# Setup phase of the graph-attention kernel: activation-table preloads, interleaving of score dot products with low parts of h, and the handover into the main loop

A Trainium2 kernel in raw Bass, reviewed for correctness before it was run.

## The reference

~~~python
import numpy as np
import jax
import jax.numpy as jnp
def _softmax(x, axis=-1):
    return jax.nn.softmax(x, axis=axis)
def _gelu(x):
    return jax.nn.gelu(x, approximate=True)
def _silu(x):
    return jax.nn.silu(x)
def _sigmoid(x):
    return jax.nn.sigmoid(x)
def _layernorm(x, axis=-1, eps=1e-05):
    m = jnp.mean(x, axis=axis, keepdims=True)
    v = jnp.var(x, axis=axis, keepdims=True)
    return (x - m) / jnp.sqrt(v + eps)
def _scatter_add(tgt, idx, src, axis=0):
    return tgt.at[idx].add(src)
def _segment_sum(src, seg, n):
    return jax.ops.segment_sum(src, seg, n)
kernel_name = 'mk_adj_resnorm_d1_adj_r2_f9843b'
def setup_inputs(seed: int=0):
    np.random.seed(seed)
    _w = jnp.asarray
    def _rec_inputs():
        import jax
        import jax.numpy as jnp
        _gk = jax.random.key(seed)
        x = -0.0002928 + 1 * jax.random.normal(jax.random.fold_in(_gk, 1), (8192, 256), jnp.float32)
        _a = jax.random.bernoulli(jax.random.fold_in(_gk, 2), 0.000976562, (8192, 8192))
        _a = jnp.logical_or(_a, jnp.swapaxes(_a, -1, -2))
        _a = jnp.logical_or(_a, jnp.eye(8192, dtype=bool))
        adj = _a.astype(jnp.int32)
        return (x, adj)
    x, adj = _rec_inputs()
    def _L0_gnn_setup():
        import jax, jax.numpy as jnp
        import numpy as np
        N = 4096
        IN_F = 256
        OUT_F = 256
        ALPHA = 0.2
        NEG_INF = -9000000000000000.0
        key = jax.random.key(seed)
        k1, k2, k3, k4, k5 = jax.random.split(key, 5)
        x = jax.random.normal(k1, (N, IN_F), dtype=jnp.float32)
        adj = jax.random.randint(k2, (N, N), 0, 2, dtype=jnp.int32)
        W = jax.random.normal(k3, (OUT_F, IN_F), dtype=jnp.float32) / np.sqrt(IN_F)
        a1 = jax.random.normal(k4, (OUT_F,), dtype=jnp.float32) / np.sqrt(2 * OUT_F)
        a2 = jax.random.normal(k5, (OUT_F,), dtype=jnp.float32) / np.sqrt(2 * OUT_F)
        return {'x': x, 'adj': adj, 'W': W, 'a1': a1, 'a2': a2}
    _L0_gnn_all = _L0_gnn_setup()
    _L0_gnn_in = {k: v for k, v in _L0_gnn_all.items() if k in ('W', 'a1', 'a2')}
    del _L0_gnn_all
    return {'x': x, 'adj': adj, 'L0_gnn_W': _L0_gnn_in['W'], 'L0_gnn_a1': _L0_gnn_in['a1'], 'L0_gnn_a2': _L0_gnn_in['a2']}
def reference(x, adj, L0_gnn_W, L0_gnn_a1, L0_gnn_a2):
    import jax
    import jax.numpy as jnp
    def _L0_gnn_ref(x, adj, W, a1, a2):
        import jax, jax.numpy as jnp
        import numpy as np
        N = 4096
        IN_F = 256
        OUT_F = 256
        ALPHA = 0.2
        NEG_INF = -9000000000000000.0
        h = x @ W.T
        src = h @ a1
        dst = h @ a2
        e = jax.nn.leaky_relu(src[:, None] + dst[None, :], negative_slope=ALPHA)
        e = jnp.where(adj == 0, jnp.float32(NEG_INF), e)
        attention = jax.nn.softmax(e, axis=1)
        h_prime = attention @ h
        return h_prime
    x = _layernorm(x + _L0_gnn_ref(x, adj, L0_gnn_W, L0_gnn_a1, L0_gnn_a2), axis=-1)
    return x
_drawn_inputs = setup_inputs
def setup_inputs(seed=0):
    import zlib
    import numpy as np
    out = dict(_drawn_inputs(seed))
    spreads = {}
    factors = {}
    for name, (base, spread) in spreads.items():
        noise = np.random.default_rng([zlib.crc32(name.encode()), seed]).standard_normal(out[name].shape)
        drawn = base * np.exp(spread * noise) if base else spread * noise
        out[name] = jnp.asarray(drawn.astype(out[name].dtype))
    for name, factor in factors.items():
        out[name] = (out[name] * factor).astype(out[name].dtype)
    return out
~~~

## The kernel before

This version passed the check below.

~~~python
from contextlib import ExitStack
import concourse.bass as bass
from concourse import mybir
F32 = mybir.dt.float32
F32R = mybir.dt.float32r
BF16 = mybir.dt.bfloat16
I32 = mybir.dt.int32
ALU = mybir.AluOpType
ACT = mybir.ActivationFunctionType
AX = mybir.AxisListType
P = 128
N = 8192
F = 256
SLOPE = 0.2
EPS = 1e-5
SAFE = 30.0
LOWEST = -3.0e38
HIGHEST_EXPONENT = 60.0
TILES = 4
ROWS = TILES * P
CHUNKS = N // ROWS
BLOCKS = N // P
PAIRS = BLOCKS // 2
RING = 4
BODY = 8
BODIES = PAIRS // BODY
SLOTS = 4
COLS = N // (BODIES * SLOTS)
TOTAL = CHUNKS * BODIES
FA = F + 2
LEAD = 4
POOL_LO = (1,3,5,7)
VEC_LO = tuple(k for k in range(BODY) if k not in POOL_LO)
CREDIT = RING
LO_CREDIT = BODY
assert BODY - 1 in POOL_LO and LEAD == RING
def gat_kernel(nc, x, adj, W, a1, a2, out):
    rows_dram = nc.dram_tensor("rows_scratch", (2, N), F32, kind="Internal").ap()
    dst_dram = nc.dram_tensor("dst_scratch", (N,), F32, kind="Internal").ap()
    adj_v = adj.rearrange("(c t p) (q n) -> c q p t n", c=CHUNKS, t=TILES, p=P, n=COLS)
    x_v = x.rearrange("(c t p) f -> c p t f", c=CHUNKS, t=TILES, p=P)
    out_v = out.rearrange("(c t p) f -> c p t f", c=CHUNKS, t=TILES, p=P)
    PIECE = ROWS
    PIECES = N // PIECE
    adj_rows_v = adj.rearrange("(t p) (q n) -> t q p n", p=P, n=PIECE)
    with ExitStack() as ctx:
        def sb(name, shape, dt):
            return ctx.enter_context(nc.sbuf_tensor(name, shape, dt))
        def sem(name):
            return ctx.enter_context(nc.semaphore(name))
        h_hi = sb("h_hi", [P, BLOCKS, FA], F32R)
        h_lo = sb("h_lo", [P, BLOCKS, F], F32R)
        adj_sb = sb("adj_sb", [P, SLOTS, TILES, COLS], BF16)
        w_hi = sb("w_hi", [P, RING, 2 * ROWS], F32R)
        w_lo = sb("w_lo", [P, RING, 2 * ROWS], F32R)
        weights = sb("weights", [P, RING, 2 * ROWS], F32)
        rows = sb("rows", [P, 2, ROWS], F32)
        xres = sb("xres", [P, TILES, F], F32)
        acc_sb = sb("acc_sb", [P, TILES, FA], F32)
        hsum = sb("hsum", [P, F], F32)
        ident_bf = sb("ident_bf", [P, P], BF16)
        src_dst = sb("src_dst", [P, 2, BLOCKS], F32)
        d_b = sb("d_b", [P, 2, BLOCKS], F32)
        top = sb("top", [P, 4], F32)
        top_all = sb("top_all", [P, 4], F32)
        shift = sb("shift", [P, 4], F32)
        unsafe = sb("unsafe", [P, 1], I32)
        row_stat = sb("row_stat", [P, 4, TILES], F32)
        bn = sb("bn", [P, TILES, 6], F32)
        mean_var = sb("mean_var", [P, TILES, 2], F32)
        w_t = acc_sb[:, 0:2, 0:F]
        w_in = acc_sb[:, 2:4, 0:F]
        u_rows = acc_sb[:, 2:4, 0:F]
        ident_f = xres[:, 0, 0:P]
        ab_t = xres[:, 1, 0:P]
        ab = xres[:, 2, 0:P]
        a12 = xres[:, 3, 0:4].rearrange("p (o a) -> p o a", o=2)
        square = [xres[:, n, P:2 * P] for n in range(4)]
        x_sum = rows[:, :, :].rearrange("p a n -> p (a n)")
        x2 = [adj_sb[:, s, :, :].rearrange("p t n -> p (t n)").bitcast(F32) for s in range(SLOTS)]
        sd_new = bn[:, :, :].rearrange("p t n -> p (t n)")[:, 0:2 * TILES]
        t_ps = ctx.enter_context(nc.psum_tensor("t_ps", [P, RING, 512], F32))
        acc = ctx.enter_context(nc.psum_tensor("acc", [P, TILES, 512], F32))
        mask_t = t_ps[:, :, :].bitcast(BF16)
        wa_loaded = sem("wa_loaded")
        ident_step = sem("ident_step")
        ident_ready = sem("ident_ready")
        w_turned = sem("w_turned")
        wt_ready = sem("wt_ready")
        x_loaded = [sem(f"x_loaded{i}") for i in range(2)]
        x_turned = sem("x_turned")
        xt_ready = sem("xt_ready")
        h_ready = sem("h_ready")
        h_hi_ready = sem("h_hi_ready")
        h_lo_ready = sem("h_lo_ready")
        squares_ready = sem("squares_ready")
        x2_loaded = [sem(f"x2_loaded{i}") for i in range(SLOTS)]
        x_summed = sem("x_summed")
        sd_dots = sem("sd_dots")
        sd_ready = sem("sd_ready")
        x_sum_turned = sem("x_sum_turned")
        x_sum_ready = sem("x_sum_ready")
        setup_step = sem("setup_step")
        general_step = sem("general_step")
        piece_step = sem("piece_step")
        exponent_step = sem("exponent_step")
        norm_step = sem("norm_step")
        norm_end_step = sem("norm_end_step")
        waited = sem("waited")
        top_ready = sem("top_ready")
        top_all_ready = sem("top_all_ready")
        flag_ready = sem("flag_ready")
        ab_ready = sem("ab_ready")
        db_ready = sem("db_ready")
        ab_turned = sem("ab_turned")
        abt_ready = sem("abt_ready")
        rows_written = sem("rows_written")
        hsum_done = sem("hsum_done")
        hsum_ready = sem("hsum_ready")
        dst_written = sem("dst_written")
        piece_loaded = sem("piece_loaded")
        piece_used = sem("piece_used")
        exponent_ready = sem("exponent_ready")
        adj_loaded = [sem(f"adj_loaded{i}") for i in range(SLOTS)]
        rows_loaded = sem("rows_loaded")
        mask_ready = sem("mask_ready")
        bare_ready = sem("bare_ready")
        weights_ready = sem("weights_ready")
        hi_ready = sem("hi_ready")
        lo_vec = sem("lo_vec")
        lo_pool = sem("lo_pool")
        pair_done = sem("pair_done")
        acc_done = sem("acc_done")
        acc_free = sem("acc_free")
        acc_used = sem("acc_used")
        xres_loaded = sem("xres_loaded")
        var_ready = sem("var_ready")
        std_ready = sem("std_ready")
        out_ready = sem("out_ready")
        out_written = sem("out_written")
        def low_part_count(k):
            made, s = (POOL_LO, lo_pool) if k % BODY in POOL_LO else (VEC_LO, lo_vec)
            return s, len(made), made.index(k % BODY) + 1 + len(made) * (k // BODY)
        def wait_low_part(eng, turn, k):
            s, per_turn, rank = low_part_count(k)
            eng.wait_ge(s, turn * per_turn + (LO_CREDIT + rank))
        def chain(eng, step, start):
            made = [0]
            def link(instruction):
                made[0] += 1
                instruction.then_inc(step, 1)
                eng.wait_ge(step, start + made[0])
            return link
        block = ctx.enter_context(nc.Block())
        @block.sync
        def _(sp):
            sp.dma_start(w_in, W.rearrange("(o p) k -> p o k", p=P)).then_inc(wa_loaded, 16)
            with nc.allow_non_contiguous_dma(reason="256 words each"):
                sp.dma_start(a12[:, :, 0], a1.rearrange("(o p) -> p o", p=P)).then_inc(wa_loaded, 16)
                sp.dma_start(a12[:, :, 1], a2.rearrange("(o p) -> p o", p=P)).then_inc(wa_loaded, 16)
            for g in range(2):
                sp.dma_start(weights[:, g, :].rearrange("p (t f) -> p t f", t=TILES),
                             x_v[g]).then_inc(x_loaded[g], 16)
            with sp.Fori(0, CHUNKS // 2 - 1) as u:
                for g in range(2):
                    sp.wait_ge(x_turned, u * 2 + (g + 1))
                    sp.dma_start(weights[:, g, :].rearrange("p (t f) -> p t f", t=TILES),
                                 x_v[u * 2 + (g + 2)]).then_inc(x_loaded[g], 16)
            sp.wait_ge(abt_ready, 1)
            sp.dma_start(rows_dram.rearrange("a (t p) -> (a t) p", p=P), ab_t).then_inc(rows_written, 16)
            sp.wait_ge(rows_written, 16)
            def load_rows(chunk):
                for a in range(2):
                    src = rows_dram[a:a + 1, bass.ds(chunk * ROWS, ROWS)]
                    sp.dma_start(rows[:, a, :], src.to_broadcast([P, ROWS])).then_inc(rows_loaded, 16)
            load_rows(0)
            sp.wait_ge(x_turned, CHUNKS)
            sp.dma_start(xres[:, :, :], x_v[0]).then_inc(xres_loaded, 16)
            def serve(c, more):
                sp.wait_ge(bare_ready, c * PAIRS + PAIRS)
                load_rows(c + 1 if more else 0)
                sp.wait_ge(out_ready, c + 1)
                sp.dma_start(out_v[c], xres[:, :, :]).then_inc(out_written, 16)
                sp.wait_ge(out_written, c * 16 + 16)
                if more:
                    sp.dma_start(xres[:, :, :], x_v[c + 1]).then_inc(xres_loaded, 16)
            with sp.Fori(0, CHUNKS - 1) as c:
                serve(c, True)
            serve(CHUNKS - 1, False)
        @block.gpsimd
        def _(pool):
            nc.gpsimd.memset(ident_bf[:, :], 0.0).then_inc(ident_step, 1)
            nc.gpsimd.memset(ident_f, 0.0).then_inc(ident_step, 1)
            pool.wait_ge(ident_step, 2)
            for m in (ident_bf[:, :], ident_f):
                nc.gpsimd.affine_select(out=m, in_=m, compare_op=ALU.not_equal, fill=1.0, base=0,
                                        pattern=[[-1, P]], channel_multiplier=1).then_inc(ident_ready, 1)
            nc.gpsimd.memset(x_sum, 0.0).then_inc(x_summed, 1)
            def load_x2(g, s):
                pool.dma_start(x2[s].rearrange("p (t f) -> p t f", t=TILES), x_v[g]).then_inc(x2_loaded[s], 16)
            def add_x2(u, s):
                pool.wait_ge(x2_loaded[s], u * 16 + 16)
                pool.wait_ge(x_summed, u * SLOTS + (s + 1))
                nc.gpsimd.tensor_tensor(x_sum, x_sum, x2[s], ALU.add).then_inc(x_summed, 1)
            for s in range(SLOTS):
                load_x2(s, s)
            with pool.Fori(0, CHUNKS // SLOTS - 1) as u:
                for s in range(SLOTS):
                    add_x2(u, s)
                    pool.wait_ge(sd_dots, u * SLOTS + (s + 1))
                    pool.wait_ge(x_summed, u * SLOTS + (s + 2))
                    load_x2(u * SLOTS + (s + SLOTS), s)
            for s in range(SLOTS):
                add_x2(CHUNKS // SLOTS - 1, s)
                pool.wait_ge(sd_dots, CHUNKS - SLOTS + s + 1)
                pool.wait_ge(x_summed, CHUNKS - SLOTS + s + 2)
                pool.dma_start(adj_sb[:, s, :, :], adj_v[0, s]).then_inc(adj_loaded[s], 16)
            pool.wait_ge(top_ready, 1)
            nc.gpsimd.partition_all_reduce(top_all[:, :], top[:, :], P,
                                           bass.bass_isa.ReduceOp.max).then_inc(top_all_ready, 1)
            pool.sem_inc(lo_pool, LO_CREDIT)
            def turn(t, refill):
                for k in range(BODY):
                    if k in POOL_LO:
                        pool.wait_ge(hi_ready, t * BODY + (CREDIT + k + 1))
                        pool.wait_ge(pair_done, t * BODY + (CREDIT + k + 1 - RING))
                        nc.gpsimd.tensor_tensor(w_lo[:, k % RING, :], weights[:, k % RING, :],
                                                w_hi[:, k % RING, :].bitcast(F32),
                                                ALU.subtract).then_inc(lo_pool, 1)
                    if k % 2 == 0:
                        continue
                    if refill:
                        nxt = t + 1
                        pool.wait_ge(mask_ready, t * BODY + (k + 1))
                        pool.dma_start(adj_sb[:, k // 2, :, :],
                                       adj_v[nxt // BODIES, (nxt % BODIES) * SLOTS + k // 2]
                                       ).then_inc(adj_loaded[k // 2], 16)
                    elif k < LEAD:
                        pool.wait_ge(mask_ready, t * BODY + (k + 1))
                        pool.dma_start(adj_sb[:, k // 2, 0, 0:P],
                                       adj_v[0, k // 2][:, 0, 0:P]).then_inc(adj_loaded[k // 2], 16)
            with pool.Fori(0, TOTAL - 1) as t:
                turn(t, True)
            turn(TOTAL - 1, False)
        def act_setup(act, u):
            for g in range(2):
                act.wait_ge(x_turned, u * 2 + (g + 1))
                for half in range(2):
                    last = nc.scalar.copy(weights[:, 2 + g, half * 512:(half + 1) * 512],
                                          t_ps[:, 2 * g + half, :])
                last.then_inc(xt_ready, 1)
            for g in range(2):
                for t in range(TILES):
                    block_of = u * (2 * TILES) + (g * TILES + t)
                    act.wait_ge(h_ready, block_of + 1)
                    nc.scalar.copy(h_hi[:, block_of, 0:F], acc[:, t, 0:F]).then_inc(h_hi_ready, 1)
        def act_main(act, general):
            act.sem_inc(hi_ready, CREDIT)
            def exponential(s, count):
                act.wait_ge(exponent_ready, count)
                nc.scalar.activation(weights[:, s, :], weights[:, s, :], ACT.Exp).then_inc(bare_ready, 1)
            def high_part(t, k):
                act.wait_ge(weights_ready, t * BODY + (CREDIT + k + 1))
                act.wait_ge(pair_done, t * BODY + (CREDIT + k + 1 - RING))
                nc.scalar.copy(w_hi[:, k % RING, :], weights[:, k % RING, :]).then_inc(hi_ready, 1)
                if general:
                    exponential((k + 1) % RING, t * BODY + (k + 2))
            def evict(c):
                act.wait_ge(acc_used, c + 1)
                for t in range(TILES):
                    if t < TILES - 1:
                        act.wait_ge(acc_done, c * (TILES - 1) + (t + 1))
                    else:
                        act.wait_ge(pair_done, c * PAIRS + (PAIRS + CREDIT))
                    nc.scalar.copy(acc_sb[:, t, :], acc[:, t, 0:FA]).then_inc(acc_free, 1)
            def deviation(c):
                act.wait_ge(var_ready, c + 1)
                nc.scalar.activation(row_stat[:, 3, :], row_stat[:, 2, :], ACT.Sqrt).then_inc(std_ready, 1)
            def first_turn(c, epilogue):
                for k in range(BODY):
                    high_part(c * BODIES, k)
                    if epilogue and k == 2:
                        evict(c - 1)
                    if epilogue and k == 5:
                        deviation(c - 1)
            def other_turns(c):
                with act.Fori(1, BODIES) as b:
                    for k in range(BODY):
                        high_part(c * BODIES + b, k)
            if general:
                exponential(0, 1)
            first_turn(0, False)
            other_turns(0)
            with act.Fori(1, CHUNKS) as c:
                first_turn(c, True)
                other_turns(c)
            evict(CHUNKS - 1)
            deviation(CHUNKS - 1)
        @block.scalar
        def _(act):
            act.sem_inc(acc_free, TILES)
            with act.Fori(0, CHUNKS // 2 - 1) as u:
                act_setup(act, u)
            act.wait_ge(flag_ready, 1)
            flag = act.value_load(unsafe[0:1, 0:1], min_val=0, max_val=1)
            with act.If(flag < 1):
                nc.scalar.activation(d_b[:, 1, :], src_dst[:, 1, :], ACT.Exp, bias=shift[:, 0:1], scale=1.0)
                nc.scalar.activation(d_b[:, 0, :], src_dst[:, 1, :], ACT.Exp, bias=shift[:, 1:2],
                                     scale=SLOPE).then_inc(db_ready, 1)
                nc.scalar.activation(ab[:, 0:BLOCKS], src_dst[:, 0, :], ACT.Exp, bias=shift[:, 2:3],
                                     scale=SLOPE - 1.0).then_inc(ab_ready, 1)
            with act.Else():
                act.wait_ge(hsum_ready, 1)
                with nc.allow_non_contiguous_dma(reason="a table of 8192 words, once"):
                    act.dma_start(dst_dram.rearrange("(t p) -> p t", p=P),
                                  src_dst[:, 1, :]).then_inc(dst_written, 16)
                act.wait_ge(dst_written, 16)
                with act.Fori(0, BLOCKS) as t:
                    with act.Fori(0, PIECES) as q:
                        act.wait_ge(piece_used, t * PIECES + (q + 1))
                        act.dma_start(rows[:, 0, :].bitcast(I32), adj_rows_v[t, q]).then_inc(piece_loaded, 16)
                        act.dma_start(rows[:, 1, :],
                                      dst_dram.rearrange("(a n) -> a n", a=1)[:, bass.ds(q * PIECE, PIECE)]
                                      .to_broadcast([P, PIECE])).then_inc(piece_loaded, 16)
            act.wait_ge(ab_turned, 1)
            nc.scalar.copy(ab_t, t_ps[:, 0, 0:P]).then_inc(abt_ready, 1)
            act_setup(act, CHUNKS // 2 - 1)
            with act.If(flag < 1):
                act_main(act, False)
            with act.Else():
                act_main(act, True)
        def vec_main(dve, general):
            dve.sem_inc(weights_ready, CREDIT)
            dve.sem_inc(lo_vec, LO_CREDIT)
            dve.sem_inc(acc_used, 1)
            def bare(c, t, k, col):
                s = k % RING
                dve.wait_ge(hi_ready, t * BODY + (CREDIT + k + 1 - RING))
                wait_low_part(dve, t, k - RING)
                dve.wait_ge(rows_loaded, c * 32 + 32)
                link = chain(dve, exponent_step, (t * BODY + k) * 4)
                for j in range(2):
                    w = weights[:, s, j * ROWS:(j + 1) * ROWS]
                    if not general:
                        last = nc.vector.tensor_scalar(w, rows[:, 0, :], d_b[:, 0, bass.ds(col + j, 1)],
                                                       d_b[:, 1, bass.ds(col + j, 1)], ALU.mult, ALU.max)
                        continue
                    link(nc.vector.tensor_scalar(w, rows[:, 1, :], d_b[:, 0, bass.ds(col + j, 1)], None, ALU.add))
                    link(nc.vector.scalar_tensor_tensor(w, rows[:, 0, :], src_dst[:, 1, bass.ds(col + j, 1)], w,
                                                        ALU.add, ALU.max))
                    last = nc.vector.tensor_scalar(w, w, HIGHEST_EXPONENT, None, ALU.min)
                last.then_inc(exponent_ready if general else bare_ready, 1)
            def masked(t, k):
                dve.wait_ge(bare_ready, t * BODY + (k + 1))
                dve.wait_ge(mask_ready, t * BODY + (k + 1))
                nc.vector.scalar_tensor_tensor(weights[:, k % RING, :], mask_t[:, k % RING, :], 0.0,
                                               weights[:, k % RING, :], ALU.not_equal,
                                               ALU.mult).then_inc(weights_ready, 1)
            def low_part(t, k):
                dve.wait_ge(hi_ready, t * BODY + (CREDIT + k + 1))
                dve.wait_ge(pair_done, t * BODY + (CREDIT + k + 1 - RING))
                nc.vector.tensor_tensor(w_lo[:, k % RING, :], weights[:, k % RING, :],
                                        w_hi[:, k % RING, :].bitcast(F32), ALU.subtract).then_inc(lo_vec, 1)
            def step(c, t, b, k):
                masked(t, k)
                if k >= 1 and (k - 1) in VEC_LO:
                    low_part(t, k - 1)
                if k + 1 < BODY:
                    bare(c, t, k + 1, b * (2 * BODY) + 2 * (k + 1))
            def start_next(c, t, b):
                bare(c, t + 1, 0, (b + 1) * (2 * BODY))
            def norm_sums(c):
                dve.wait_ge(acc_free, c * TILES + 2 * TILES)
                dve.wait_ge(xres_loaded, c * 16 + 16)
                link = chain(dve, norm_step, c * 6)
                den = acc_sb[:, :, F]
                link(nc.vector.tensor_scalar(row_stat[:, 0, :], den, 0.0, None, ALU.is_equal))
                link(nc.vector.scalar_tensor_tensor(row_stat[:, 1, :], row_stat[:, 0, :], float(N), den,
                                                    ALU.mult, ALU.add))
                link(nc.vector.reciprocal(row_stat[:, 1, :], row_stat[:, 1, :]))
                for t in range(TILES):
                    last = nc.vector.scalar_tensor_tensor(acc_sb[:, t, 0:F], hsum[:, :], row_stat[:, 0, t:t + 1],
                                                          acc_sb[:, t, 0:F], ALU.mult, ALU.add)
                link(last)
                for t in range(TILES):
                    last = nc.vector.scalar_tensor_tensor(xres[:, t, :], acc_sb[:, t, 0:F], row_stat[:, 1, t:t + 1],
                                                          xres[:, t, :], ALU.mult, ALU.add)
                last.then_inc(acc_used, 1)
                dve.wait_ge(acc_used, c + 2)
                for t in range(TILES):
                    last = nc.vector.bn_stats(bn[:, t, :], xres[:, t, :])
                link(last)
                dve.sem_inc(waited, 1)
                for t in range(TILES):
                    last = nc.vector.bn_aggr(mean_var[:, t, :], bn[:, t, :])
                link(last)
                nc.vector.tensor_scalar(row_stat[:, 2, :], mean_var[:, :, 1], EPS, None,
                                        ALU.add).then_inc(var_ready, 1)
            def normalise(c):
                dve.wait_ge(std_ready, c + 1)
                link = chain(dve, norm_end_step, c)
                link(nc.vector.reciprocal(row_stat[:, 3, :], row_stat[:, 3, :]))
                for t in range(TILES):
                    last = nc.vector.tensor_scalar(xres[:, t, :], xres[:, t, :], mean_var[:, t, 0:1],
                                                   row_stat[:, 3, t:t + 1], ALU.subtract, ALU.mult)
                last.then_inc(out_ready, 1)
            def first_turn(c, epilogue):
                for k in range(BODY):
                    step(c, c * BODIES, 0, k)
                    if epilogue and k == 4:
                        norm_sums(c - 1)
                    if epilogue and k == 6:
                        normalise(c - 1)
                start_next(c, c * BODIES, 0)
            def other_turns(c):
                with dve.Fori(1, BODIES - 1) as b:
                    for k in range(BODY):
                        step(c, c * BODIES + b, b, k)
                    start_next(c, c * BODIES + b, b)
                b = BODIES - 1
                for k in range(BODY):
                    step(c, c * BODIES + b, b, k)
                bare(c + 1, c * BODIES + BODIES, 0, 0)
            bare(0, 0, 0, 0)
            first_turn(0, False)
            other_turns(0)
            with dve.Fori(1, CHUNKS) as c:
                first_turn(c, True)
                other_turns(c)
            norm_sums(CHUNKS - 1)
            normalise(CHUNKS - 1)
        @block.vector
        def _(dve):
            link = chain(dve, setup_step, 0)
            dve.sem_inc(h_lo_ready, TILES)
            dve.wait_ge(wa_loaded, 48)
            for o in range(2):
                for v in range(2):
                    last = nc.vector.tensor_scalar(square[o * 2 + v], w_in[:, 0, 0:P], 0.0, a12[:, o, v:v + 1],
                                                   ALU.mult, ALU.add)
            last.then_inc(squares_ready, 1)
            dve.wait_ge(w_turned, 1)
            nc.vector.tensor_copy(w_t, t_ps[:, 0, :].rearrange("p (k o) -> p k o", k=2)).then_inc(wt_ready, 1)
            link(nc.vector.tensor_copy(u_rows, t_ps[:, 1, :].rearrange("p (v k) -> p v k", v=2)))
            nc.vector.memset(square[0], 1.0).then_inc(squares_ready, 1)
            nc.vector.memset(h_hi[:, :, F:F + 1].bitcast(F32), 1.0)
            nc.vector.memset(h_hi[:, :, F + 1:FA].bitcast(F32), 0.0)
            dve.sem_inc(sd_ready, 1)
            def dots(u, s):
                dve.wait_ge(x2_loaded[s], u * 16 + 16)
                dve.wait_ge(sd_ready, u * SLOTS + (s + 1))
                for v in range(2):
                    for t in range(TILES):
                        n = v * TILES + t
                        last = nc.vector.tensor_tensor_reduce(
                            out=w_lo[:, v, t * F:(t + 1) * F],
                            in0=x2[s][:, t * F:(t + 1) * F], in1=u_rows[:, v, :], scale=1.0, scalar=0.0,
                            op0=ALU.mult, op1=ALU.add, accum_out=sd_new[:, n:n + 1])
                last.then_inc(sd_dots, 1)
                dve.wait_ge(sd_dots, u * SLOTS + (s + 1))
                nc.vector.tensor_copy(src_dst[:, :, bass.ds(u * (SLOTS * TILES) + s * TILES, TILES)],
                                      sd_new.rearrange("p (v t) -> p v t", v=2)).then_inc(sd_ready, 1)
            def low_h(g):
                for t in range(TILES):
                    dve.wait_ge(h_hi_ready, g * TILES + (t + 1))
                    nc.vector.tensor_tensor(h_lo[:, g * TILES + t, :], acc[:, t, 0:F],
                                            h_hi[:, g * TILES + t, 0:F].bitcast(F32),
                                            ALU.subtract).then_inc(h_lo_ready, 1)
            with dve.Fori(0, CHUNKS // SLOTS) as u:
                for s in range(SLOTS):
                    dots(u, s)
                    if s < SLOTS - 1:
                        low_h(u * (SLOTS - 1) + s)
            dve.wait_ge(sd_ready, CHUNKS + 1)
            link(nc.vector.tensor_scalar(d_b[:, :, :], src_dst[:, :, :], -1.0, None, ALU.mult))
            nc.vector.reduce_max(top[:, 0:2], src_dst[:, :, :], AX.X)
            nc.vector.reduce_max(top[:, 2:4], d_b[:, :, :], AX.X).then_inc(top_ready, 1)
            low_h(CHUNKS - 4)
            dve.wait_ge(top_all_ready, 1)
            for n, factor in enumerate((-1.0, -SLOPE, SLOPE - 1.0)):
                nc.vector.tensor_scalar(shift[:, n:n + 1], top_all[:, 1:2], factor, None, ALU.mult)
            link(nc.vector.reduce_max(shift[:, 3:4], top_all[:, :], AX.X))
            nc.vector.tensor_scalar(unsafe[:, :], shift[:, 3:4], SAFE, None, ALU.is_gt).then_inc(flag_ready, 1)
            low_h(CHUNKS - 3)
            dve.wait_ge(x_sum_turned, 1)
            nc.vector.tensor_copy(xres[:, 1:3, P:2 * P],
                                  t_ps[:, 2, 0:2 * P].rearrange("p (k n) -> p k n", k=2)).then_inc(x_sum_ready, 1)
            dve.wait_ge(hsum_done, 1)
            nc.vector.tensor_copy(hsum[:, :], t_ps[:, 3, 0:F]).then_inc(hsum_ready, 1)
            dve.wait_ge(flag_ready, 1)
            flag = dve.value_load(unsafe[0:1, 0:1], min_val=0, max_val=1)
            with dve.If(flag < 1):
                nc.vector.memset(ab[:, BLOCKS:2 * BLOCKS], 0.0).then_inc(ab_ready, 1)
            with dve.Else():
                link = chain(dve, general_step, 0)
                link(nc.vector.memset(ab[:, BLOCKS:2 * BLOCKS], LOWEST))
                dve.sem_inc(piece_used, 1)
                with dve.Fori(0, BLOCKS) as t:
                    with dve.Fori(0, PIECES) as q:
                        link = chain(dve, piece_step, (t * PIECES + q) * 3)
                        link(nc.vector.memset(t_ps[:, 1, :], LOWEST))
                        dve.wait_ge(piece_loaded, (t * PIECES + q) * 32 + 32)
                        dve.sem_inc(waited, 1)
                        link(nc.vector.copy_predicated(t_ps[:, 1, :], rows[:, 0, :].bitcast(I32),
                                                       rows[:, 1, :]))
                        link(nc.vector.reduce_max(shift[:, 0:1], t_ps[:, 1, :], AX.X))
                        nc.vector.tensor_tensor(ab[:, bass.ds(t + BLOCKS, 1)], ab[:, bass.ds(t + BLOCKS, 1)],
                                                shift[:, 0:1], ALU.max).then_inc(piece_used, 1)
                dve.wait_ge(piece_used, BLOCKS * PIECES + 1)
                link = chain(dve, general_step, 1)
                m, a, s = ab[:, BLOCKS:2 * BLOCKS], ab[:, 0:BLOCKS], src_dst[:, 0, :]
                link(nc.vector.tensor_tensor(m, m, s, ALU.add))
                link(nc.vector.scalar_tensor_tensor(m, m, SLOPE, m, ALU.mult, ALU.max))
                link(nc.vector.tensor_tensor(a, s, m, ALU.subtract))
                link(nc.vector.scalar_tensor_tensor(m, s, SLOPE, m, ALU.mult, ALU.subtract))
                link(nc.vector.tensor_scalar(d_b[:, 0, :], src_dst[:, 1, :], SLOPE, None, ALU.mult))
                dve.sem_inc(ab_ready, 2)
            low_h(CHUNKS - 2)
            low_h(CHUNKS - 1)
            with dve.If(flag < 1):
                dve.wait_ge(db_ready, 1)
                vec_main(dve, False)
            with dve.Else():
                vec_main(dve, True)
        @block.tensor
        def _(pe):
            pe.sem_inc(pair_done, CREDIT)
            pe.wait_ge(ident_ready, 2)
            pe.wait_ge(wa_loaded, 48)
            for k in range(2):
                for o in range(2):
                    nc.tensor.transpose(t_ps[:, 0, k * F + o * P:k * F + (o + 1) * P],
                                        w_in[:, o, k * P:(k + 1) * P], ident_f)
            pe.wait_ge(squares_ready, 1)
            for v in range(2):
                for o in range(2):
                    last = nc.tensor.matmul(t_ps[:, 1, v * F:(v + 1) * F], square[o * 2 + v], w_in[:, o, :],
                                            start=(o == 0), stop=(o == 1))
            last.then_inc(w_turned, 1)
            pe.wait_ge(squares_ready, 2)
            pe.wait_ge(wt_ready, 1)
            def make_h(u):
                for g in range(2):
                    pe.wait_ge(x_loaded[g], u * 16 + 16)
                    for t in range(TILES):
                        for k in range(2):
                            n = (t % 2) * 2 + k
                            last = nc.tensor.transpose(t_ps[:, 2 * g + t // 2, n * P:(n + 1) * P],
                                                       weights[:, g, t * F + k * P:t * F + (k + 1) * P], ident_f)
                    last.then_inc(x_turned, 1)
                for g in range(2):
                    pe.wait_ge(xt_ready, u * 2 + (g + 1))
                    for t in range(TILES):
                        pe.wait_ge(h_lo_ready, u * (2 * TILES) + (g * TILES + t + 1))
                        for k in range(2):
                            n = t * 2 + k
                            last = nc.tensor.matmul(acc[:, t, 0:F], weights[:, 2 + g, n * P:(n + 1) * P],
                                                    w_t[:, k, :], start=(k == 0), stop=(k == 1))
                        last.then_inc(h_ready, 1)
            with pe.Fori(0, CHUNKS // 2 - 1) as u:
                make_h(u)
            pe.wait_ge(x_summed, CHUNKS + 1)
            for k in range(2):
                for t in range(TILES):
                    last = nc.tensor.matmul(t_ps[:, 2, k * P:(k + 1) * P],
                                            x_sum[:, t * F + k * P:t * F + (k + 1) * P], square[0],
                                            start=(t == 0), stop=(t == TILES - 1))
            last.then_inc(x_sum_turned, 1)
            pe.wait_ge(x_sum_ready, 1)
            for k in range(2):
                last = nc.tensor.matmul(t_ps[:, 3, 0:F], square[1 + k], w_t[:, k, :], start=(k == 0), stop=(k == 1))
            last.then_inc(hsum_done, 1)
            pe.wait_ge(ab_ready, 2)
            nc.tensor.transpose(t_ps[:, 0, 0:P], ab, ident_f).then_inc(ab_turned, 1)
            pe.wait_ge(abt_ready, 1)
            pe.wait_ge(hsum_ready, 1)
            make_h(CHUNKS // 2 - 1)
            pe.wait_ge(h_lo_ready, BLOCKS + TILES)
            def turn_mask(t, k):
                slot = (k % BODY) // 2
                pe.wait_ge(adj_loaded[slot], (t + k // BODY) * 16 + 16)
                for j in range(2):
                    col = ((k % 2) * 2 + j) * P
                    for i in range(TILES):
                        last = nc.tensor.transpose(mask_t[:, k % RING, j * ROWS + i * P:j * ROWS + (i + 1) * P],
                                                   adj_sb[:, slot, i, col:col + P], ident_bf[:, :])
                last.then_inc(mask_ready, 1)
            def turn(c, t, b, first, final):
                for k in range(BODY):
                    pe.wait_ge(hi_ready, t * BODY + (CREDIT + k + 1))
                    turn_mask(t, k + LEAD)
                    wait_low_part(pe, t, k)
                    for i in range(TILES):
                        if first and k == 0:
                            pe.wait_ge(acc_free, c * TILES + (i + 1))
                        for j in range(2):
                            n = b * (2 * BODY) + (2 * k + j)
                            at = slice(j * ROWS + i * P, j * ROWS + (i + 1) * P)
                            begin = first and k == 0 and j == 0
                            end = final and k == BODY - 1 and j == 1
                            nc.tensor.matmul(acc[:, i, 0:FA], w_hi[:, k % RING, at], h_hi[:, n, :],
                                             start=begin, stop=False)
                            nc.tensor.matmul(acc[:, i, 0:F], w_hi[:, k % RING, at], h_lo[:, n, :],
                                             start=False, stop=False)
                            last = nc.tensor.matmul(acc[:, i, 0:FA], w_lo[:, k % RING, at], h_hi[:, n, :],
                                                    start=False, stop=end)
                        if final and k == BODY - 1 and i < TILES - 1:
                            last.then_inc(acc_done, 1)
                    last.then_inc(pair_done, 1)
            for k in range(LEAD):
                turn_mask(0, k)
            with pe.Fori(0, CHUNKS) as c:
                turn(c, c * BODIES, 0, True, False)
                with pe.Fori(1, BODIES - 1) as b:
                    turn(c, c * BODIES + b, b, False, False)
                turn(c, c * BODIES + (BODIES - 1), BODIES - 1, False, True)
_OUTS = [((N, F), "float32")]
_INS = ["x", "adj", "L0_gnn_W", "L0_gnn_a1", "L0_gnn_a2"]
def kernel(**inputs):
    import numpy as _np
    import concourse.bacc as _bacc
    from concourse import mybir as _mybir
    from concourse.bass_utils import run_bass_kernel_spmd as _run
    nc = _bacc.Bacc("TRN2", target_bir_lowering=False, num_devices=1)
    arrays, args = {}, []
    for name in _INS:
        a = _np.ascontiguousarray(inputs[name])
        arrays[f"in_{name}_dram"] = a
        args.append(nc.dram_tensor(f"in_{name}_dram", a.shape, _mybir.dt.from_np(a.dtype),
                                   kind="ExternalInput").ap())
    shape, dtype = _OUTS[0]
    args.append(nc.dram_tensor("out_0_dram", shape, _mybir.dt.from_np(_np.dtype(dtype)),
                               kind="ExternalOutput").ap())
    gat_kernel(nc, *args)
    r = _run(nc, [arrays], core_ids=[0])
    return r.results[0]["out_0_dram"]
~~~

## The change

The change shortens the setup phase before the main attention loop. It asks ScalarE to load the Exp table at the start and the Sqrt table on entry to the safe main path, so that no table switch lands on a critical wait. It spreads the low-part subtractions of h between the score dot products one 128-row block at a time, so that PE gets its accumulator banks back sooner. It also lets VectorE make the first bare weights before the last h chunk is finished, and lets PE transpose the first four masks before it waits for the last low parts.

~~~diff
--- before.py
+++ after.py
@@ -255,8 +255,10 @@
                     act.wait_ge(h_ready, block_of + 1)
                     nc.scalar.copy(h_hi[:, block_of, 0:F], acc[:, t, 0:F]).then_inc(h_hi_ready, 1)
         def act_main(act, general):
             act.sem_inc(hi_ready, CREDIT)
+            if not general:
+                nc.scalar.preload_act_table(ACT.Sqrt)
             def exponential(s, count):
                 act.wait_ge(exponent_ready, count)
                 nc.scalar.activation(weights[:, s, :], weights[:, s, :], ACT.Exp).then_inc(bare_ready, 1)
             def high_part(t, k):
@@ -298,8 +300,9 @@
             deviation(CHUNKS - 1)
         @block.scalar
         def _(act):
             act.sem_inc(acc_free, TILES)
+            nc.scalar.preload_act_table(ACT.Exp)
             with act.Fori(0, CHUNKS // 2 - 1) as u:
                 act_setup(act, u)
             act.wait_ge(flag_ready, 1)
             flag = act.value_load(unsafe[0:1, 0:1], min_val=0, max_val=1)
@@ -328,9 +331,9 @@
             with act.If(flag < 1):
                 act_main(act, False)
             with act.Else():
                 act_main(act, True)
-        def vec_main(dve, general):
+        def vec_main(dve, general, low_h_chunk):
             dve.sem_inc(weights_ready, CREDIT)
             dve.sem_inc(lo_vec, LO_CREDIT)
             dve.sem_inc(acc_used, 1)
             def bare(c, t, k, col):
@@ -421,8 +424,9 @@
                 for k in range(BODY):
                     step(c, c * BODIES + b, b, k)
                 bare(c + 1, c * BODIES + BODIES, 0, 0)
             bare(0, 0, 0, 0)
+            low_h_chunk(CHUNKS - 1)
             first_turn(0, False)
             other_turns(0)
             with dve.Fori(1, CHUNKS) as c:
                 first_turn(c, True)
@@ -445,44 +449,48 @@
             nc.vector.memset(square[0], 1.0).then_inc(squares_ready, 1)
             nc.vector.memset(h_hi[:, :, F:F + 1].bitcast(F32), 1.0)
             nc.vector.memset(h_hi[:, :, F + 1:FA].bitcast(F32), 0.0)
             dve.sem_inc(sd_ready, 1)
-            def dots(u, s):
-                dve.wait_ge(x2_loaded[s], u * 16 + 16)
-                dve.wait_ge(sd_ready, u * SLOTS + (s + 1))
+            def dots(u, s, t):
+                if t == 0:
+                    dve.wait_ge(x2_loaded[s], u * 16 + 16)
+                    dve.wait_ge(sd_ready, u * SLOTS + (s + 1))
                 for v in range(2):
+                    last = nc.vector.tensor_tensor_reduce(
+                        out=w_lo[:, v, t * F:(t + 1) * F], in0=x2[s][:, t * F:(t + 1) * F], in1=u_rows[:, v, :],
+                        scale=1.0, scalar=0.0, op0=ALU.mult, op1=ALU.add,
+                        accum_out=sd_new[:, v * TILES + t:v * TILES + t + 1])
+                if t == TILES - 1:
+                    last.then_inc(sd_dots, 1)
+                    dve.wait_ge(sd_dots, u * SLOTS + (s + 1))
+                    nc.vector.tensor_copy(src_dst[:, :, bass.ds(u * (SLOTS * TILES) + s * TILES, TILES)],
+                                          sd_new.rearrange("p (v t) -> p v t", v=2)).then_inc(sd_ready, 1)
+            def low_h(n, t):
+                dve.wait_ge(h_hi_ready, n + 1)
+                nc.vector.tensor_tensor(h_lo[:, n, :], acc[:, t, 0:F], h_hi[:, n, 0:F].bitcast(F32),
+                                        ALU.subtract).then_inc(h_lo_ready, 1)
+            def low_h_chunk(g):
+                for t in range(TILES):
+                    low_h(g * TILES + t, t)
+            with dve.Fori(0, CHUNKS // SLOTS) as u:
+                made = 0
+                for s in range(SLOTS):
                     for t in range(TILES):
-                        n = v * TILES + t
-                        last = nc.vector.tensor_tensor_reduce(
-                            out=w_lo[:, v, t * F:(t + 1) * F],
-                            in0=x2[s][:, t * F:(t + 1) * F], in1=u_rows[:, v, :], scale=1.0, scalar=0.0,
-                            op0=ALU.mult, op1=ALU.add, accum_out=sd_new[:, n:n + 1])
-                last.then_inc(sd_dots, 1)
-                dve.wait_ge(sd_dots, u * SLOTS + (s + 1))
-                nc.vector.tensor_copy(src_dst[:, :, bass.ds(u * (SLOTS * TILES) + s * TILES, TILES)],
-                                      sd_new.rearrange("p (v t) -> p v t", v=2)).then_inc(sd_ready, 1)
-            def low_h(g):
-                for t in range(TILES):
-                    dve.wait_ge(h_hi_ready, g * TILES + (t + 1))
-                    nc.vector.tensor_tensor(h_lo[:, g * TILES + t, :], acc[:, t, 0:F],
-                                            h_hi[:, g * TILES + t, 0:F].bitcast(F32),
-                                            ALU.subtract).then_inc(h_lo_ready, 1)
-            with dve.Fori(0, CHUNKS // SLOTS) as u:
-                for s in range(SLOTS):
-                    dots(u, s)
-                    if s < SLOTS - 1:
-                        low_h(u * (SLOTS - 1) + s)
+                        dots(u, s, t)
+                        if t < TILES - 1:
+                            low_h(u * ((SLOTS - 1) * TILES) + made, made % TILES)
+                            made += 1
             dve.wait_ge(sd_ready, CHUNKS + 1)
             link(nc.vector.tensor_scalar(d_b[:, :, :], src_dst[:, :, :], -1.0, None, ALU.mult))
             nc.vector.reduce_max(top[:, 0:2], src_dst[:, :, :], AX.X)
             nc.vector.reduce_max(top[:, 2:4], d_b[:, :, :], AX.X).then_inc(top_ready, 1)
-            low_h(CHUNKS - 4)
+            low_h_chunk(CHUNKS - 4)
             dve.wait_ge(top_all_ready, 1)
             for n, factor in enumerate((-1.0, -SLOPE, SLOPE - 1.0)):
                 nc.vector.tensor_scalar(shift[:, n:n + 1], top_all[:, 1:2], factor, None, ALU.mult)
             link(nc.vector.reduce_max(shift[:, 3:4], top_all[:, :], AX.X))
             nc.vector.tensor_scalar(unsafe[:, :], shift[:, 3:4], SAFE, None, ALU.is_gt).then_inc(flag_ready, 1)
-            low_h(CHUNKS - 3)
+            low_h_chunk(CHUNKS - 3)
             dve.wait_ge(x_sum_turned, 1)
             nc.vector.tensor_copy(xres[:, 1:3, P:2 * P],
                                   t_ps[:, 2, 0:2 * P].rearrange("p (k n) -> p k n", k=2)).then_inc(x_sum_ready, 1)
             dve.wait_ge(hsum_done, 1)
@@ -514,15 +522,14 @@
                 link(nc.vector.tensor_tensor(a, s, m, ALU.subtract))
                 link(nc.vector.scalar_tensor_tensor(m, s, SLOPE, m, ALU.mult, ALU.subtract))
                 link(nc.vector.tensor_scalar(d_b[:, 0, :], src_dst[:, 1, :], SLOPE, None, ALU.mult))
                 dve.sem_inc(ab_ready, 2)
-            low_h(CHUNKS - 2)
-            low_h(CHUNKS - 1)
+            low_h_chunk(CHUNKS - 2)
             with dve.If(flag < 1):
                 dve.wait_ge(db_ready, 1)
-                vec_main(dve, False)
+                vec_main(dve, False, low_h_chunk)
             with dve.Else():
-                vec_main(dve, True)
+                vec_main(dve, True, low_h_chunk)
         @block.tensor
         def _(pe):
             pe.sem_inc(pair_done, CREDIT)
             pe.wait_ge(ident_ready, 2)
@@ -574,9 +581,8 @@
             nc.tensor.transpose(t_ps[:, 0, 0:P], ab, ident_f).then_inc(ab_turned, 1)
             pe.wait_ge(abt_ready, 1)
             pe.wait_ge(hsum_ready, 1)
             make_h(CHUNKS // 2 - 1)
-            pe.wait_ge(h_lo_ready, BLOCKS + TILES)
             def turn_mask(t, k):
                 slot = (k % BODY) // 2
                 pe.wait_ge(adj_loaded[slot], (t + k // BODY) * 16 + 16)
                 for j in range(2):
@@ -608,8 +614,9 @@
                             last.then_inc(acc_done, 1)
                     last.then_inc(pair_done, 1)
             for k in range(LEAD):
                 turn_mask(0, k)
+            pe.wait_ge(h_lo_ready, BLOCKS + TILES)
             with pe.Fori(0, CHUNKS) as c:
                 turn(c, c * BODIES, 0, True, False)
                 with pe.Fori(1, BODIES - 1) as b:
                     turn(c, c * BODIES + b, b, False, False)
~~~

## The check

The check is the build for the chip, then a run in the instruction-level simulator with its race detector on. The run must end, and the outputs must be finite and agree with the reference within bounds. The ways it can end:

A. it passes
B. a data race: two accesses to the same memory (SBUF, PSUM or DRAM) that nothing orders, a PSUM bank conflict among them
C. a semaphore race: a wait that different increments can meet, or an increment or clear that is not ordered with a wait and can change what the wait sees
D. deadlock or hang: instructions wait on each other for ever, whether the build finds the cycle, the simulator stops, or the run times out
E. NaN or inf turns up in an output or on the way
F. wrong values: finite, but they differ from the reference by more than the check allows
G. a read of memory that was never written or still holds another tile's data, or an access out of bounds
H. the build refuses the kernel: no space, an operand or instruction that the hardware rules do not allow, or a check of the builder such as low-precision accumulation
I. the chip stops the program with an error

## The review, before the run

Constants: CHUNKS = 16, TILES = 4, BLOCKS = 64, SLOTS = RING = LEAD = 4. The `h_lo_ready` credit is 4.

**1. Early `bare(0, 0, 0, 0)` (riskiest).**
- It writes `weights[:, 0, :]`, which setup uses as the x landing buffer for even chunks. The last user is PE's g = 0 transposes in `make_h(7)`.
- VectorE has just run `low_h_chunk(14)`, whose last wait is `h_hi_ready >= 60`.
- That wait implies an ACT copy after `h_ready`, a PE matmul after `xt_ready >= 15`, and an ACT copy after `x_turned >= 15`. The transposes and the x DMA into slot 0 are therefore complete.
- Slots 2 and 3 hold transposed x. The g = 1 matmuls of chunk 15 read slot 3, but `bare` for k = 1, 2, 3 comes after `low_h_chunk(15)`, which waits for `h_hi_ready >= 64`.
- `rows` and `d_b` keep their guards, `rows_loaded` and `db_ready`.

**2. Deadlock around that move.**
- `bare` waits for `hi_ready >= 1`, which ACT gives only on entering `act_main`, after passing the wait `h_ready >= 64`.
- Block 63 on PE needs `h_lo_ready >= 64`, which is 4 credits plus 60 low parts. Chunk 14 ends at exactly 60, and `low_h_chunk(CHUNKS - 2)` runs before `vec_main`, so there is no cycle.
- The low-part wait for k = -4 is `lo_vec >= 7`; `vec_main` has already added 8.
- In the general branch, ACT's `exponential(0, 1)` needs only the first `bare`.

**3. Moved PE wait.**
- `turn_mask(0, 0..3)` now overwrites `t_ps` banks 0–3 before `h_lo_ready >= 68`.
- The last readers of those banks are ACT's copies into `weights[:, 2 + g]`. PE passed `xt_ready >= 16` inside `make_h(7)`, so they are done.
- Earlier readers are closed by `x_sum_ready`, `abt_ready` and `hsum_ready`. The general path's use of bank 1 is closed by `ab_ready`.
- VectorE may still read `acc` during the mask transposes, but `acc` is four other banks.
- The first main matmul into `acc` still follows the wait. 4 + 64 = 68 is reached exactly, and it also implies that all of `h_hi` is written.
- `adj_loaded[0]` and `adj_loaded[1]` are loaded by Pool without waiting on h directly.

**4. Interleaved loop.**
- `made` runs 0..11 per trip: four s values times three t values. `u * ((SLOTS - 1) * TILES)` steps by 12, so n covers 0..47 once.
- Since 12 is a multiple of 4, `made % TILES` is the right `acc` bank. Chunks 12, 13, 14 and 15 follow, with none missing or doubled.
- Block n needs low part n − 4, and VectorE makes them in order. Pool's x2 chain waits only on `sd_dots`, `x_summed` and its DMAs, never on h. No wait cycle exists.
- PE's loop up to chunk 13 needs low parts only through chunk 12. These are issued before `top_all_ready` is awaited.

**5. Dot buffers.**
- `sd_dots` is still incremented by the last dot, v = 1 and t = 3, so refills of x2 wait for every read.
- `sd_new` is read after that wait. The next t = 0 waits for the copy through `sd_ready`. Later t values follow on the same engine.
- The extra VectorE instructions in between touch only `acc`, `h_hi` and `h_lo`.
- The `w_lo` scratch is rewritten only after the `sd_dots` wait.

**6. Semaphores.** No new incrementing engine is added to any semaphore. The `sem_inc` credits in `vec_main` come before `low_h_chunk(15)`, but no consumer can act on them before it has real data.

**7. Tables.** ScalarE executes in order. The Trainium skill page "ScalarE: Activation LUTs" says copy is in every set and that the compiler places a load before each activation needing one. A preload can therefore be redundant, but it cannot change a value. What remains open is whether the builder accepts `preload_act_table` outside and inside an `If`; nothing shown settles that.

**8. Numerics, shapes, space.** The arithmetic and operands are the same, the dynamic block index of `low_h` reaches at most 47 of 64 in the loop, and there are no new allocations. `vec_main` gets its third argument at both calls.

The place that deserves the least trust is the early `bare` on slot 0, followed by the preload call itself.

A 88%, B 4%, C 1%, D 2%, E 0.5%, F 1%, G 0.5%, H 2.5%, I 0.5%

Forecast: A

## The result

The version passed the check.

## Which parts matter

Each of these was run through the same check:

- the change without its part at lines 259 to 259 (from `def exponential(s, count):`) of the kernel before: passed the check
- the change without its part at lines 578 to 612 (from `pe.wait_ge(h_lo_ready, BLOCKS + TILES)`) of the kernel before: passed the check

## Why

The version passed. No failed run is shown, so the small slips described below are worked out from the code and are not run.

**Early `bare(0, 0, 0, 0)` against setup's use of `weights`.** This first weight write now comes before `low_h_chunk(CHUNKS - 1)`. Its own wait on `hi_ready` is for 0 * 8 + 4 + 0 + 1 - 4 = 1. ACT supplies that only with `act.sem_inc(hi_ready, CREDIT)`, after `act_setup(act, CHUNKS // 2 - 1)`. By then ACT has waited for `x_turned` 16 and `h_ready` 64, so PE's transposes out of slots 0 and 1 and its matmuls out of slots 2 and 3 are done. Slot 0 is free when VectorE writes it.

**No wait cycle through that same line.** In PE's code, `make_h(CHUNKS // 2 - 1)` comes before the main turns, and its block 63 waits for `h_lo_ready` 56 + 4 + 3 + 1 = 64. In VectorE's code, the credit of 4 and the low parts of chunks 0 to 14 come before `vec_main`. These give 4 + 60 = 64, so PE, then ACT, then `bare` can proceed.

If chunk 14 had been moved behind `bare` as well, the count would stop at 4 + 56 = 60. PE would wait for 61, ACT for PE's `h_ready`, and VectorE for ACT's `hi_ready`, for ever. One chunk is exactly what the four credits allow. Not run.

**Mask transposes before the low parts are finished.** `turn_mask(0, k)` for k = 0 to 3 overwrites all four banks of `t_ps`. Their last readers are ACT's copies into `weights[:, 2 + g, ...]`, and PE has already waited for `xt_ready` 16 inside `make_h`. VectorE may still be reading `acc`, which lies in other banks. The run with the wait left in its old place also passed, so both positions pass the check, and by the argument above the move changes only when the masks are made. A mask transpose issued after PE's x transposes into its bank but before the `xt_ready` wait that releases that bank would have raced with ACT's copies. Not run.

**First main matmuls into `acc`.** They follow `pe.wait_ge(h_lo_ready, BLOCKS + TILES)`, that is 68 = 4 + 64, met only by the last low part. VectorE's code also puts `low_h_chunk(CHUNKS - 1)` before the first `masked`, which PE's first turn needs through `weights_ready` and `hi_ready`. Whether that path alone would satisfy the race detector is not run.

**Interleaved loop.** `made` takes 0 to 11 in each of four trips, so the blocks are 0 to 47, each once and in order. The bank `made % TILES` agrees with the block because 12 is a multiple of 4. A stride other than 12 per trip would repeat or skip blocks. Using `t` as the bank would also fail: t runs only over 0 to 2 there, so block 3 would read bank 0. Neither was run.

**Dots.** `sd_dots` rises only at `t == TILES - 1`, so Pool refills `x2[s]` after all eight reads. `sd_new` is copied after that wait, and the next `t == 0` waits for `sd_ready`.

**Table preloads.** Without the Sqrt preload the change also passed, so that preload is not needed for right values. The builder accepts both calls. The Exp preload was not isolated.

**What is not settled.** With the shown inputs, `src` and `dst` have a spread of roughly 0.7, far below `SAFE = 30.0`. By that estimate the check ran only the `flag < 1` branch. The general branch was built, but its order rests on reading. No timing is shown, so nothing says that the change is faster.

## On a chip

The Trainium skill's page "ScalarE: Activation LUTs" says that a function missing from the active table set does not fault but writes smooth wrong values, and that the compiler normally places the needed loads. A simulator pass does not show that the chip's loads end up right around `preload_act_table` and the `If` branches. Whether the preloads and the earlier masks save time on a chip is also open, since nothing shown measures it.

## The review in hindsight

The forecast was right. The deciding step was item 2: block 63 on PE needs `h_lo_ready` 64, the credit plus sixty low parts gives 64, and `low_h_chunk(CHUNKS - 2)` stays ahead of `vec_main`. That count separates this order from one that hangs. Item 3 named the last readers of the `t_ps` banks and the wait that releases them, and the run without the moved wait shows that either place passes the check.

Item 1 was right but took a longer road than needed. It ordered slot 0 through `h_hi_ready >= 60` and discussed the slots for k = 1 to 3 separately. The `hi_ready` wait quoted in item 2 already implies that all of ACT's setup waits are past, which frees all four slots at once.

Item 6 stated that no consumer can act on the early credits without giving the numbers. They hold for the first turn: ACT's `high_part` waits for `weights_ready` 5 against a credit of 4, and PE waits for `lo_vec` 9 against 8.

The review argued for both branches, but it did not say that the shown inputs probably exercise only the safe one.

## What to carry to other kernels

When work is moved behind a wait that another engine must satisfy, recount the credit plus what has been produced before that wait against the largest value that the other engines need in order to satisfy it. Here 4 + 60 met 64 exactly. When a wait is moved later, list what the newly early instructions overwrite and find the wait that releases each last reader; here the mask banks were already free, and both positions passed. When one loop is woven into another, check the running index over all trips and that its remainder still names the right bank.
